# Step driver shared by the five engines: rolled loops replaced by a fully unrolled Python loop

A Trainium2 kernel in raw Bass, reviewed for correctness before it was run.

## The reference

~~~python
import numpy as np
import jax
import jax.numpy as jnp
def _softmax(x, axis=-1):
    return jax.nn.softmax(x, axis=axis)
def _gelu(x):
    return jax.nn.gelu(x, approximate=True)
def _silu(x):
    return jax.nn.silu(x)
def _sigmoid(x):
    return jax.nn.sigmoid(x)
def _layernorm(x, axis=-1, eps=1e-05):
    m = jnp.mean(x, axis=axis, keepdims=True)
    v = jnp.var(x, axis=axis, keepdims=True)
    return (x - m) / jnp.sqrt(v + eps)
def _scatter_add(tgt, idx, src, axis=0):
    return tgt.at[idx].add(src)
def _segment_sum(src, seg, n):
    return jax.ops.segment_sum(src, seg, n)
kernel_name = 'mk_recurrent_d1_jaxref_r8_177ea9'
def setup_inputs(seed: int=0):
    np.random.seed(seed)
    _w = jnp.asarray
    def _L0_attn_setup():
        import jax, jax.numpy as jnp
        import numpy as np
        B_SZ, T, D_IN, H = (8, 128, 128, 128)
        key = jax.random.key(seed)
        ks = jax.random.split(key, 9)
        lim_u = 1.0 / np.sqrt(D_IN)
        return {'x': jax.random.normal(ks[0], (B_SZ, T, D_IN), dtype=jnp.float32), 'W_u': jax.random.uniform(ks[1], (H, D_IN), jnp.float32, -lim_u, lim_u), 'b_u': jax.random.uniform(ks[2], (H,), jnp.float32, -lim_u, lim_u), 'W_g': jax.random.uniform(ks[3], (H, D_IN), jnp.float32, -lim_u, lim_u), 'b_g': jax.random.uniform(ks[4], (H,), jnp.float32, -lim_u, lim_u), 'A': jnp.eye(H, dtype=jnp.float32) * 0.6, 'Bm': jax.random.normal(ks[5], (H, H), dtype=jnp.float32), 'Cm': jax.random.normal(ks[6], (H, H), dtype=jnp.float32), 'D': jax.random.normal(ks[7], (H,), dtype=jnp.float32)}
    _L0_attn_in = _L0_attn_setup()
    def _L0_ffn_setup():
        import jax, jax.numpy as jnp
        import numpy as np
        DIM = 128
        DEPTH = 6
        HEADS = 16
        DIM_HEAD = 64
        WINDOW = 32
        INNER = HEADS * DIM_HEAD
        DIM_INNER = int(DIM * 4 * 2 / 3)
        QK_SCALE = 8.0
        def shift_tokens(t):
            a, s = jnp.split(t, 2, -1)
            s = jnp.pad(s, ((0, 0), (1, 0), (0, 0)))[:, :-1]
            return jnp.concatenate([a, s], -1)
        def l2norm(t):
            return t / jnp.maximum(jnp.linalg.norm(t, axis=-1, keepdims=True), 1e-12)
        def rotate_half(x):
            x1, x2 = jnp.split(x, 2, -1)
            return jnp.concatenate([-x2, x1], -1)
        def rotary_tables(n):
            half = jnp.arange(0, DIM_HEAD, 2, dtype=jnp.float32)
            inv_freq = 1.0 / 10000.0 ** (half / DIM_HEAD)
            t = jnp.arange(n, dtype=jnp.float32)
            freqs = t[:, None] * inv_freq[None, :]
            freqs = jnp.concatenate([freqs, freqs], -1)
            base_scale = (half + 0.4 * DIM_HEAD) / (1.4 * DIM_HEAD)
            power = (t - n // 2) / (WINDOW // 2)
            scale = base_scale[None, :] ** power[:, None]
            scale = jnp.concatenate([scale, scale], -1)
            return (freqs, scale)
        def local_attention(q, k, v):
            b, h, n, d = q.shape
            w = WINDOW
            nw = n // w
            bq = q.reshape(b, h, nw, w, d)
            bk = k.reshape(b, h, nw, w, d)
            bv = v.reshape(b, h, nw, w, d)
            def look(t):
                p = jnp.pad(t, ((0, 0), (0, 0), (1, 0), (0, 0), (0, 0)))
                return jnp.concatenate([p[:, :, :nw], p[:, :, 1:]], axis=3)
            bk2, bv2 = (look(bk), look(bv))
            seq = jnp.arange(n).reshape(nw, w)
            seq_p = jnp.pad(seq, ((1, 0), (0, 0)), constant_values=-1)
            jt = jnp.concatenate([seq_p[:nw], seq_p[1:]], axis=1)
            it = seq[:, :, None]
            jb = jt[:, None, :]
            mask = (it < jb) | (it > jb + w) | (jb == -1)
            sim = jnp.einsum('bhwie,bhwje->bhwij', bq, bk2) * QK_SCALE
            sim = jnp.where(mask, -jnp.finfo(sim.dtype).max, sim)
            attn = jax.nn.softmax(sim, -1)
            out = jnp.einsum('bhwij,bhwje->bhwie', attn, bv2)
            return out.reshape(b, h, n, d)
        def attn_layer(x, Wqkv, qs, ksc, Wo):
            b, n, _ = x.shape
            qkv = x @ Wqkv
            q, k, v = jnp.split(qkv, 3, -1)
            sh = lambda t: t.reshape(b, n, HEADS, DIM_HEAD).transpose(0, 2, 1, 3)
            q, k, v = (sh(q), sh(k), sh(v))
            q = l2norm(q) * qs
            k = l2norm(k) * ksc
            freqs, scale = rotary_tables(n)
            cos, sin = (jnp.cos(freqs), jnp.sin(freqs))
            q = q * cos * scale + rotate_half(q) * sin * scale
            inv = 1.0 / scale
            k = k * cos * inv + rotate_half(k) * sin * inv
            out = local_attention(q, k, v)
            out = out.transpose(0, 2, 1, 3).reshape(b, n, INNER)
            return out @ Wo
        def ffn_layer(x, g, bln, W1, b1, W2, b2):
            mu = x.mean(-1, keepdims=True)
            var = ((x - mu) ** 2).mean(-1, keepdims=True)
            xn = (x - mu) / jnp.sqrt(var + 1e-05) * g + bln
            hg = xn @ W1 + b1
            a, gate = jnp.split(hg, 2, -1)
            return a * jax.nn.gelu(gate, approximate=False) @ W2 + b2
        key = jax.random.key(seed)
        ks = jax.random.split(key, 8)
        B, N = (2, 256)
        init = lambda k, shape: jax.random.normal(k, shape, jnp.float32) * 0.02
        return {'x': jax.random.normal(ks[0], (B, N, DIM), jnp.float32), 'Wqkv': init(ks[1], (DEPTH, DIM, 3 * INNER)), 'q_scale': jnp.ones((DEPTH, DIM_HEAD), jnp.float32), 'k_scale': jnp.ones((DEPTH, DIM_HEAD), jnp.float32), 'Wo': init(ks[2], (DEPTH, INNER, DIM)), 'ln_g': jnp.ones((DEPTH, DIM), jnp.float32), 'ln_b': jnp.zeros((DEPTH, DIM), jnp.float32), 'W1': init(ks[3], (DEPTH, DIM, 2 * DIM_INNER)), 'b1': jnp.zeros((DEPTH, 2 * DIM_INNER), jnp.float32), 'W2': init(ks[4], (DEPTH, DIM_INNER, DIM)), 'b2': jnp.zeros((DEPTH, DIM), jnp.float32)}
    _L0_ffn_in = _L0_ffn_setup()
    _d = {'L0_attn_x': _L0_attn_in['x'], 'L0_attn_W_u': _L0_attn_in['W_u'], 'L0_attn_b_u': _L0_attn_in['b_u'], 'L0_attn_W_g': _L0_attn_in['W_g'], 'L0_attn_b_g': _L0_attn_in['b_g'], 'L0_attn_A': _L0_attn_in['A'], 'L0_attn_Bm': _L0_attn_in['Bm'], 'L0_attn_Cm': _L0_attn_in['Cm'], 'L0_attn_D': _L0_attn_in['D'], 'L0_ffn_Wqkv': _L0_ffn_in['Wqkv'], 'L0_ffn_q_scale': _L0_ffn_in['q_scale'], 'L0_ffn_k_scale': _L0_ffn_in['k_scale'], 'L0_ffn_Wo': _L0_ffn_in['Wo'], 'L0_ffn_ln_g': _L0_ffn_in['ln_g'], 'L0_ffn_ln_b': _L0_ffn_in['ln_b'], 'L0_ffn_W1': _L0_ffn_in['W1'], 'L0_ffn_b1': _L0_ffn_in['b1'], 'L0_ffn_W2': _L0_ffn_in['W2'], 'L0_ffn_b2': _L0_ffn_in['b2']}
    _x0 = _d['L0_attn_x']
    _d['L0_attn_x'] = jax.random.normal(jax.random.fold_in(jax.random.key(seed), 1), (8, 256, 128), dtype=_x0.dtype)
    del _x0
    return _d
def reference(L0_attn_x, L0_attn_W_u, L0_attn_b_u, L0_attn_W_g, L0_attn_b_g, L0_attn_A, L0_attn_Bm, L0_attn_Cm, L0_attn_D, L0_ffn_Wqkv, L0_ffn_q_scale, L0_ffn_k_scale, L0_ffn_Wo, L0_ffn_ln_g, L0_ffn_ln_b, L0_ffn_W1, L0_ffn_b1, L0_ffn_W2, L0_ffn_b2):
    def _L0_attn_ref(x, W_u, b_u, W_g, b_g, A, Bm, Cm, D):
        import jax, jax.numpy as jnp
        import numpy as np
        B_SZ, T, D_IN, H = (8, 128, 128, 128)
        u = jax.nn.gelu(jnp.einsum('btd,hd->bth', x, W_u) + b_u, approximate=False) * jax.nn.sigmoid(jnp.einsum('btd,hd->bth', x, W_g) + b_g)
        uB = jnp.einsum('btd,hd->tbh', u, Bm)
        def step(s, uB_t):
            s = s @ A.T + uB_t
            y = s @ Cm.T + D
            return (s, y)
        s0 = jnp.zeros((x.shape[0], A.shape[0]), dtype=x.dtype)
        _, ys = jax.lax.scan(step, s0, uB)
        return jnp.transpose(ys, (1, 0, 2))
    def _L0_ffn_ref(x, Wqkv, q_scale, k_scale, Wo, ln_g, ln_b, W1, b1, W2, b2):
        import jax, jax.numpy as jnp
        import numpy as np
        DIM = 128
        DEPTH = 6
        HEADS = 16
        DIM_HEAD = 64
        WINDOW = 32
        INNER = HEADS * DIM_HEAD
        DIM_INNER = int(DIM * 4 * 2 / 3)
        QK_SCALE = 8.0
        def shift_tokens(t):
            a, s = jnp.split(t, 2, -1)
            s = jnp.pad(s, ((0, 0), (1, 0), (0, 0)))[:, :-1]
            return jnp.concatenate([a, s], -1)
        def l2norm(t):
            return t / jnp.maximum(jnp.linalg.norm(t, axis=-1, keepdims=True), 1e-12)
        def rotate_half(x):
            x1, x2 = jnp.split(x, 2, -1)
            return jnp.concatenate([-x2, x1], -1)
        def rotary_tables(n):
            half = jnp.arange(0, DIM_HEAD, 2, dtype=jnp.float32)
            inv_freq = 1.0 / 10000.0 ** (half / DIM_HEAD)
            t = jnp.arange(n, dtype=jnp.float32)
            freqs = t[:, None] * inv_freq[None, :]
            freqs = jnp.concatenate([freqs, freqs], -1)
            base_scale = (half + 0.4 * DIM_HEAD) / (1.4 * DIM_HEAD)
            power = (t - n // 2) / (WINDOW // 2)
            scale = base_scale[None, :] ** power[:, None]
            scale = jnp.concatenate([scale, scale], -1)
            return (freqs, scale)
        def local_attention(q, k, v):
            b, h, n, d = q.shape
            w = WINDOW
            nw = n // w
            bq = q.reshape(b, h, nw, w, d)
            bk = k.reshape(b, h, nw, w, d)
            bv = v.reshape(b, h, nw, w, d)
            def look(t):
                p = jnp.pad(t, ((0, 0), (0, 0), (1, 0), (0, 0), (0, 0)))
                return jnp.concatenate([p[:, :, :nw], p[:, :, 1:]], axis=3)
            bk2, bv2 = (look(bk), look(bv))
            seq = jnp.arange(n).reshape(nw, w)
            seq_p = jnp.pad(seq, ((1, 0), (0, 0)), constant_values=-1)
            jt = jnp.concatenate([seq_p[:nw], seq_p[1:]], axis=1)
            it = seq[:, :, None]
            jb = jt[:, None, :]
            mask = (it < jb) | (it > jb + w) | (jb == -1)
            sim = jnp.einsum('bhwie,bhwje->bhwij', bq, bk2) * QK_SCALE
            sim = jnp.where(mask, -jnp.finfo(sim.dtype).max, sim)
            attn = jax.nn.softmax(sim, -1)
            out = jnp.einsum('bhwij,bhwje->bhwie', attn, bv2)
            return out.reshape(b, h, n, d)
        def attn_layer(x, Wqkv, qs, ksc, Wo):
            b, n, _ = x.shape
            qkv = x @ Wqkv
            q, k, v = jnp.split(qkv, 3, -1)
            sh = lambda t: t.reshape(b, n, HEADS, DIM_HEAD).transpose(0, 2, 1, 3)
            q, k, v = (sh(q), sh(k), sh(v))
            q = l2norm(q) * qs
            k = l2norm(k) * ksc
            freqs, scale = rotary_tables(n)
            cos, sin = (jnp.cos(freqs), jnp.sin(freqs))
            q = q * cos * scale + rotate_half(q) * sin * scale
            inv = 1.0 / scale
            k = k * cos * inv + rotate_half(k) * sin * inv
            out = local_attention(q, k, v)
            out = out.transpose(0, 2, 1, 3).reshape(b, n, INNER)
            return out @ Wo
        def ffn_layer(x, g, bln, W1, b1, W2, b2):
            mu = x.mean(-1, keepdims=True)
            var = ((x - mu) ** 2).mean(-1, keepdims=True)
            xn = (x - mu) / jnp.sqrt(var + 1e-05) * g + bln
            hg = xn @ W1 + b1
            a, gate = jnp.split(hg, 2, -1)
            return a * jax.nn.gelu(gate, approximate=False) @ W2 + b2
        for i in range(DEPTH):
            x = attn_layer(shift_tokens(x), Wqkv[i], q_scale[i], k_scale[i], Wo[i]) + x
            x = ffn_layer(shift_tokens(x), ln_g[i], ln_b[i], W1[i], b1[i], W2[i], b2[i]) + x
        return x
    x = L0_attn_x
    xn = _layernorm(x, axis=-1)
    s = _L0_attn_ref(xn, L0_attn_W_u, L0_attn_b_u, L0_attn_W_g, L0_attn_b_g, L0_attn_A, L0_attn_Bm, L0_attn_Cm, L0_attn_D)
    g = _silu(_L0_ffn_ref(xn, L0_ffn_Wqkv, L0_ffn_q_scale, L0_ffn_k_scale, L0_ffn_Wo, L0_ffn_ln_g, L0_ffn_ln_b, L0_ffn_W1, L0_ffn_b1, L0_ffn_W2, L0_ffn_b2))
    x = x + s * g
    return x
_drawn_inputs = setup_inputs
def setup_inputs(seed=0):
    import zlib
    import numpy as np
    out = dict(_drawn_inputs(seed))
    spreads = {'L0_ffn_q_scale': (1.0, 0.6),
     'L0_ffn_k_scale': (1.0, 0.6),
     'L0_ffn_ln_g': (1.0, 0.6),
     'L0_ffn_ln_b': (0.0, 0.8),
     'L0_ffn_b1': (0.0, 0.472),
     'L0_ffn_b2': (0.0, 0.1)}
    factors = {}
    for name, (base, spread) in spreads.items():
        noise = np.random.default_rng([zlib.crc32(name.encode()), seed]).standard_normal(out[name].shape)
        drawn = base * np.exp(spread * noise) if base else spread * noise
        out[name] = jnp.asarray(drawn.astype(out[name].dtype))
    for name, factor in factors.items():
        out[name] = (out[name] * factor).astype(out[name].dtype)
    return out
~~~

## The kernel before

This version passed the check below.

Parts that the change does not touch are left out, as marked.

~~~python
from contextlib import ExitStack
import numpy as np
import concourse.bass as bass
from concourse import mybir
F32 = mybir.dt.float32
F32R = mybir.dt.float32r
BF16 = mybir.dt.bfloat16
I32 = mybir.dt.int32
ALU = mybir.AluOpType
ACT = mybir.ActivationFunctionType
AX_X = mybir.AxisListType.X
P = 128
B, N, D = 8, 256, 128
DEPTH, HEADS, DH, WINDOW = 6, 16, 64, 32
INNER = HEADS * DH
FF = int(D * 4 * 2 / 3)
FCH = [(c * P, min(P, FF - c * P)) for c in range(-(-FF // P))]
NCH = len(FCH)
QK_SCALE = 8.0
STEPS = DEPTH * B
NORMS = 4 * 8
SLOTS = 8
UNITS = STEPS * SLOTS
HP = HEADS // 2
WIN = WINDOW
NW_TOK = N // WIN
KEYS = 2 * WIN
PAD = WINDOW
NT = N // P
WPT = P // WIN
QPS = HEADS // 4
QUADS = STEPS * QPS
T = B * N
TILES = T // P
LOG_N = N.bit_length() - 1
Y_SLOT = 12
L_SS, L_NEWTON, L_SCALE, L_TR = 2, 4, 6, 7
L_V = 6
L_S, L_EXP, L_NORM, L_PT, L_PV = 11, 12, 13, 14, 15
F_WO, F_MID, F_MEAN, F_CENT, F_SQ, F_VAR, F_VCOPY, F_DIAG = 19, 23, 25, 26, 26, 26, 27, 28
F_BC, F_XN, F_AFF, F_W1, F_GEL, F_HID, F_W2, F_END = 28, 29, 31, 32, 32, 33, 34, 35
LEAD = 6
RSQRT_SEED = float(0x5F1FFFF9)
NEWTON = ((0.703952253, 0.703952253 * 2.38924456), (0.5, 1.5))
C_ID, C_MASK, C_TAB = 0, P, P + 4 * KEYS
C_ALL = C_TAB + 4 * NT * DH
R_G, R_B, R_B1A, R_B1G, R_B2 = 0, 1, 2, 2 + NCH, 2 + 2 * NCH
R_ALL = 3 + 2 * NCH
def live(unit, count):
    return 0 <= unit < count if isinstance(unit, int) else True
def unit(s, par, v, lag):
    back = (v - lag) // SLOTS
    return s * SLOTS + v - lag, (v - lag) % SLOTS, s + back, (par + back) % 2
def quad(s, par, v, lag):
    if (v - lag) % 2:
        return -1, 0, s, par
    back = (v - lag) // SLOTS
    k = (v - lag) % SLOTS // 2
    return (s + back) * QPS + k, k, s + back, (par + back) % 2
def batch(s, par, v, lag):
    back = (v - lag) // SLOTS
    here = (v - lag) % SLOTS == 0 and live(s + back, STEPS)
    return (s + back if here else None), (par + back) % 2
def v_units(s, v, lag):
    return upto(s * (SLOTS // 2) + (v - lag) // 2 + 1, STEPS * (SLOTS // 2))
def pv_units(s, v):
    return upto(s * QPS + (v - L_PV) // 2 + 1, QUADS)
def s_units(s, v):
    return upto(s * QPS + (v - L_S) // 2 + 1, QUADS)
def upto(count, most):
    return min(count, most) if isinstance(count, int) else count
def wait(eng, sem, count):
    if not isinstance(count, int) or count > 0:
        eng.wait_ge(sem, count)
def in_fill(s, v, end):
    return 2 * (s * SLOTS + v) + end if isinstance(s, int) else 10 ** 6
def scan_pieces():
    pieces = []
    ups = [(r, 2 ** (r + 1) - 1, N >> (r + 1)) for r in range(LOG_N)]
    downs = [(r, 3 * 2 ** r - 1, (N >> (r + 1)) - 1) for r in reversed(range(LOG_N - 1))]
    for r, first, count in ups + downs:
        nb = min(B, 512 // count)
        pieces += [(r, 2 ** r, first, count, b0, nb) for b0 in range(0, B, nb)]
    return pieces
def all_steps(eng, step):
    for s in range(LEAD):
        step(s, s % 2, s % B)
    with eng.Fori(0, DEPTH - 1) as l:
        for i in range(LEAD, LEAD + B):
            step(B * l + i, i % 2, i % B)
    with eng.Fori(((DEPTH - 1) * B + LEAD) // 2, STEPS // 2) as j:
        step(2 * j, 0, None)
        step(2 * j + 1, 1, None)
    for s in range(STEPS, STEPS + LEAD):
        step(s, s % 2, None)
def gated_mix_kernel(nc, x, rec_w, rec_b, wqkv, wo, w1, w2, params, qk_scales, consts, y_spill, out):
    with ExitStack() as ctx:
        def sb(name, shape, dt=F32):
            return ctx.enter_context(nc.sbuf_tensor(name, shape, dt))
        def sem(name):
            return ctx.enter_context(nc.semaphore(name))
        cst = sb("cst", [P, C_ALL])
        ident = cst[:, C_ID:C_ID + P]
        ident_bf = sb("ident_bf", [P, P], BF16)
        mask_bf = sb("mask_bf", [P, 4 * KEYS], BF16)
        mean_w = sb("mean_w", [P, P])
        ones = sb("ones", [P, P])
        scales = sb("scales", [P, 2, DH])
        wq_sb = sb("wq_sb", [P, 3 * INNER])
        wo_sb = sb("wo_sb", [P, HP, D])
        w1_sb = sb("w1_sb", [P, 2 * FF])
        w2_sb = sb("w2_sb", [P, NCH, D])
        prm = sb("prm", [P, R_ALL])
        xT = sb("xT", [P, B, N])
        x_sh = sb("x_sh", [P, 2, N])
        table = sb("table", [P, 2, 2, NT, DH])
        sq = sb("sq", [P, 4, 512])
        t12 = sb("t12", [P, 8, 2, 512])
        ss = sb("ss", [P, 2, NORMS])
        rn = sb("rn", [P, 2, NORMS])
        minus_half = sb("minus_half", [P, NT])
        var = sb("var", [P, NT])
        rstd = sb("rstd", [P, NT])
        QT = sb("QT", [P, 2, HP, N])
        KT = sb("KT", [P, 2, HP, PAD + N])
        V = sb("V", [P, 2, NW_TOK, HP * DH])
        v_tok = sb("v_tok", [P, NT, INNER])
        mx = sb("mx", [P, QPS, 8])
        sm = sb("sm", [P, QPS, 8])
        rs = sb("rs", [P, QPS, 8])
        E = sb("E", [P, QPS, 512])
        PT = sb("PT", [P, 2, 4, P])
        OT = sb("OT", [P, 2, HP, N])
        xm = sb("xm", [P, 2, N])
        xs = sb("xs", [P, N])
        xc = sb("xc", [P, N])
        xq = sb("xq", [P, N])
        diag = xq[:, :].rearrange("p (t q) -> p t q", t=NT)
        hid = sb("hid", [P, NCH, N])
        x_tok = V[:, 0, 0:4, :].rearrange("p a b -> p (a b)").rearrange("p (t d) -> p t d", d=D)
        o_tok = V[:, 0, 4:8, :].rearrange("p a b -> p (a b)").rearrange("p (t d) -> p t d", d=D)
        U = V[:, 1, 0:4, :].rearrange("p a b -> p (a b)")
        yT = OT[:, 1, :, :]
        y_back = V[:, 1, 0:4, :].rearrange("p a b -> p (a b)").rearrange("p (b n) -> p b n", b=B)
        G = V[:, 1, 4:8, :].rearrange("p a b -> p (a b)")
        Z = U.rearrange("p (b n) -> p b n", b=B)
        rw = E[:, 0:2, :].rearrange("p a k -> p (a k)")[:, 0:6 * P].rearrange("p (a n) -> p a n", n=P)
        rb = sb("rb", [P, 3])
        powers = OT[:, 1, :, :].rearrange("p a b -> p (a b)").rearrange("p (r a n) -> p r a n", a=2, n=P)
        stats = sb("stats", [P, TILES, 6])
        mv = sb("mv", [P, TILES, 2])
        rst = sb("rst", [P, TILES])
        eps = sb("eps", [P, 1])
        def bank(name, count=1):
            return ctx.enter_context(nc.psum_tensor(name, [P, count, 512], F32))
        S2, O2, F2 = bank("S2", 2), bank("O2", 2), bank("F2", 2)
        QK_ps = bank("QKb")[:, 0, :]
        VT_ps = bank("VTb")[:, 0, :]
        PT_ps = S2[:, 0, :]
        V_ps = S2[:, 1, :]
        F_ps = [F2[:, 0, :], F2[:, 1, :]]
        nw_x, nw_t = (O2[:, 0, N + NORMS * i:N + NORMS * (i + 1)] for i in range(2))
        banks = [S2[:, 0, :], S2[:, 1, :], O2[:, 0, :], O2[:, 1, :], F_ps[0], F_ps[1], QK_ps, VT_ps]
        in_x, in_rec, in_cst, in_scl = sem("in_x"), sem("in_rec"), sem("in_cst"), sem("in_scl")
        in_wo, in_ffn = sem("in_wo"), sem("in_ffn")
        in_qk = [sem(f"in_qk{c}") for c in range(4)]
        in_v = [sem(f"in_v{c}") for c in range(2)]
        set_pool, set_dve = sem("set_pool"), sem("set_dve")
        st_done, mv_done, sd_done, ln_done, lnT_ready, xT_done = (
            sem("st_done"), sem("mv_done"), sem("sd_done"), sem("ln_done"), sem("lnT_ready"), sem("xT_done"))
        rec_mm, rec_act, u_done, uB_ready, Z_done, pow_ready, pow_done, yT_done = (
            sem("rec_mm"), sem("rec_act"), sem("u_done"), sem("uB_ready"), sem("Z_done"), sem("pow_ready"),
            sem("pow_done"), sem("yT_done"))
        scan_ready = sem("scan_ready")
        x_staged, tab_done = sem("x_staged"), sem("tab_done")
        qk_ready, sq_done, t12_done, ss_done = sem("qk_ready"), sem("sq_done"), sem("t12_done"), sem("ss_done")
        add_done, nw_seq, qk_norm = sem("add_done"), sem("nw_seq"), sem("qk_norm")
        tr_ready, tr_evac, v_ready, v_evac = sem("tr_ready"), sem("tr_evac"), sem("v_ready"), sem("v_evac")
        v_moved = [sem(f"v_moved{c}") for c in range(4)]
        y_saved, in_y = sem("y_saved"), sem("in_y")
        zeroed = sem("zeroed")
        s_ready, max_done, sub_done, exp_done = sem("s_ready"), sem("max_done"), sem("sub_done"), sem("exp_done")
        sum_done, rs_done, p_norm = sem("sum_done"), sem("rs_done"), sem("p_norm")
        pt_ready, pt_evac, o_ready, o_evac = sem("pt_ready"), sem("pt_evac"), sem("o_ready"), sem("o_evac")
        wo_ready, mean_ready, var_ready, bc_ready, w1_ready, w2_ready = (
            sem("wo_ready"), sem("mean_ready"), sem("var_ready"), sem("bc_ready"), sem("w1_ready"), sem("w2_ready"))
        mid_done, xs_done, cent_done, xq_done = (
            sem("mid_done"), sem("xs_done"), sem("cent_done"), sem("xq_done"))
        var_copied, rstd_done, diag_done, xr_done, xn_done, gel_done, hid_done, ff_final = (
            sem("var_copied"), sem("rstd_done"), sem("diag_done"), sem("xr_done"), sem("xn_done"), sem("gel_done"), sem("hid_done"),
            sem("ff_final"))
        g_done, prod_done, oT_ready, o_done, stored = (
            sem("g_done"), sem("prod_done"), sem("oT_ready"), sem("o_done"), sem("stored"))
        in_x2 = sem("in_x2")
        BANK_WO, BANK_MEAN, BANK_VAR = F_ps[0], F_ps[0], F_ps[0]
        BANK_BC, BANK_W2 = F_ps[1], F_ps[1]
        BANK_W1 = [F_ps[1], F_ps[0], F_ps[1]]
        NW_OPS = 2 + 3 * len(NEWTON)
        QK_COLS = [kind * INNER + 512 * half for half in range(2) for kind in range(2)]
        V_COLS = [2 * INNER + 512 * c for c in range(2)]
        def v_moves(tile):
            own = [(w, WIN, WIN * (w % WPT)) for w in range(WPT * tile, WPT * (tile + 1))]
            prev = [(w + 1, 0, WIN * (w % WPT)) for w in range(WPT * tile, WPT * (tile + 1)) if w + 1 < NW_TOK]
            return own + prev
        def moved(st, c):
            return st * len(v_moves(c // 2)) * 16
        def newton_count(st, half):
            return (2 * st + half + 1) * NW_OPS
        def newtons_begun(s, v):
            return upto(2 * s + (v - L_NEWTON) // 4 + 1, 2 * STEPS) * NW_OPS
        SCAN = scan_pieces()
        def scan_z(piece, back):
            _, k, first, count, b0, nb = piece
            t0 = first - back
            return Z[:, b0:b0 + nb, t0:t0 + 2 * k * (count - 1) + 1:2 * k]
        def scan_bank(i, piece):
            count, nb = piece[3], piece[5]
            return banks[2 + i % 4][:, 0:nb * count].rearrange("p (b n) -> p b n", b=nb)
        block = ctx.enter_context(nc.Block())
        @block.sync
        def _(sp):
            sp.dma_start(x_tok, x.rearrange("b (t p) d -> p (b t) d", p=P)).then_inc(in_x, 16)
            sp.dma_start(cst[:, :], consts).then_inc(in_cst, 16)
            sp.dma_start(rw[:, :, :], rec_w).then_inc(in_rec, 16)
            sp.dma_start(rb[:, :], rec_b).then_inc(in_rec, 16)
            sp.dma_start(scales[:, :, :], qk_scales[0]).then_inc(in_scl, 16)
            for c, col in enumerate(QK_COLS):
                sp.dma_start(wq_sb[:, col:col + 512], wqkv[0, :, col:col + 512]).then_inc(in_qk[c], 16)
            for c, col in enumerate(V_COLS):
                sp.dma_start(wq_sb[:, col:col + 512], wqkv[0, :, col:col + 512]).then_inc(in_v[c], 16)
            sp.dma_start(wo_sb[:, :, :], wo[0]).then_inc(in_wo, 16)
            sp.dma_start(w1_sb[:, :], w1[0]).then_inc(in_ffn, 16)
            sp.dma_start(w2_sb[:, :, :], w2[0]).then_inc(in_ffn, 16)
            sp.dma_start(prm[:, :], params[0]).then_inc(in_ffn, 16)
            def load_layer(s, v, b_):
                last, l = (s, (s + 1) // B) if b_ == B - 1 else (s - 1 - b_, s // B)
                slot = ((b_ + 1) % B) * SLOTS + v
                for c, col in enumerate(QK_COLS):
                    unit_ = 4 * (c // 2) + 2 + c % 2
                    if slot == unit_ + 1:
                        wait(sp, qk_ready, last * SLOTS + unit_ + 1)
                        sp.dma_start(wq_sb[:, col:col + 512],
                                     wqkv[bass.ds(l, 1)].rearrange("o p n -> (o p) n")[:, col:col + 512])\
                          .then_inc(in_qk[c], 16)
                for c, col in enumerate(V_COLS):
                    if slot == L_V + 4 + 2 * c + 1:
                        wait(sp, v_ready, last * (SLOTS // 2) + 2 + c + 1)
                        sp.dma_start(wq_sb[:, col:col + 512],
                                     wqkv[bass.ds(l, 1)].rearrange("o p n -> (o p) n")[:, col:col + 512])\
                          .then_inc(in_v[c], 16)
                if slot == 1:
                    wait(sp, tab_done, l * 2)
                    sp.dma_start(scales[:, :, :], qk_scales[bass.ds(l, 1)].rearrange("o p c d -> (o p) c d"))\
                      .then_inc(in_scl, 16)
                if slot == F_WO + 4:
                    wait(sp, wo_ready, l * B)
                    sp.dma_start(wo_sb[:, :, :], wo[bass.ds(l, 1)].rearrange("o p h n -> (o p) h n")).then_inc(in_wo, 16)
                if slot == F_END + 1:
                    wait(sp, ff_final, l * B)
                    sp.dma_start(w1_sb[:, :], w1[bass.ds(l, 1)].rearrange("o p n -> (o p) n")).then_inc(in_ffn, 16)
                    sp.dma_start(w2_sb[:, :, :], w2[bass.ds(l, 1)].rearrange("o p c n -> (o p) c n"))\
                      .then_inc(in_ffn, 16)
                    sp.dma_start(prm[:, :], params[bass.ds(l, 1)].rearrange("o p n -> (o p) n")).then_inc(in_ffn, 16)
            def step(s, par, b_):
                for v in range(SLOTS):
                    if b_ is not None and not isinstance(s, int):
                        load_layer(s, v, b_)
                    if isinstance(s, int) and s * SLOTS + v == Y_SLOT:
                        sp.wait_ge(yT_done, 4)
                        sp.dma_start(y_spill, yT).then_inc(y_saved, 16)
                    u, vv, st, pr = unit(s, par, v, L_V)
                    if live(u, UNITS) and vv % 2 == 0:
                        c = vv // 2
                        tile, head = c // 2, c % 2
                        if vv == 0:
                            wait(sp, o_ready, (st - 1) * QPS)
                            wait(sp, zeroed, st + 1 if isinstance(st, int) and st < 2 else 2)
                        wait(sp, v_evac, v_units(st, vv, 0))
                        for w, to, row in v_moves(tile):
                            sp.dma_start(V[64 * head + to:64 * head + to + WIN, pr, w, :],
                                         v_tok[row:row + WIN, tile, 512 * head:512 * (head + 1)])\
                              .then_inc(v_moved[c], 16)
            all_steps(sp, step)
            sp.wait_ge(o_ready, QUADS)
            sp.dma_start(x_tok, x.rearrange("b (t p) d -> p (b t) d", p=P)).then_inc(in_x2, 16)
            sp.wait_ge(y_saved, 16)
            sp.dma_start(y_back, y_spill).then_inc(in_y, 16)
            for c in range(4):
                sp.wait_ge(o_done, c + 1)
                sp.dma_start(out[2 * c:2 * c + 2].rearrange("b (t p) d -> p (b t) d", p=P),
                             o_tok[:, 4 * c:4 * c + 4, :]).then_inc(stored, 16)
            sp.wait_ge(stored, 64)
        @block.tensor
        def _(pe):
            pe.wait_ge(in_cst, 16)
# ... lines 296 to 303 left out
            def square(r, out_):
                if r > 1:
                    pe.wait_ge(pow_done, r - 1)
                at, a_ = (rw[:, 3, :], rw[:, 2, :]) if r == 1 else (powers[:, r - 1, 0, :], powers[:, r - 1, 1, :])
                pe.matmul(out_[:, 0:P], a_, at, start=True, stop=True)
                pe.matmul(out_[:, P:2 * P], at, a_, start=True, stop=True).then_inc(pow_ready, 1)
# ... lines 310 to 324 left out
            def recurrence(i):
                if i < len(SCAN):
                    r, b0 = SCAN[i][0], SCAN[i][4]
                    pe.wait_ge(Z_done, 4 + i - (b0 > 0))
                    pe.matmul(scan_bank(i, SCAN[i]), rw[:, 3, :] if r == 0 else powers[:, r, 0, :],
                              scan_z(SCAN[i], SCAN[i][1]), start=True, stop=True).then_inc(scan_ready, 1)
                elif i < len(SCAN) + 4:
# ... lines 332 to 339 left out
            def project(out_, pr, tile, col):
                return pe.matmul(out_, x_sh[:, pr, P * tile:P * (tile + 1)], wq_sb[:, col:col + 512],
                                 start=True, stop=True)
            def step(s, par, b_):
                for v in range(SLOTS):
                    g = s * SLOTS + v
# ... lines 346 to 454 left out
                    if f is not None:
                        if pr == 0:
                            wait(pe, in_ffn, (f // B + 1) * 48)
                        wait(pe, xn_done, f + 1)
                        wait(pe, mid_done, upto(f + 2, STEPS))
                        ff_w1(f, pr, [0, 1])
                    f, pr = batch(s, par, v, F_HID)
                    if f is not None:
                        ff_w1(f, pr, [2])
            def ff_w1(f, par, chunks):
                for r_ in chunks:
# ... lines 466 to 470 left out
                    pe.matmul(fb[0:w, N:2 * N], w1_sb[:, FF + c0:FF + c0 + w], xc[:, :],
                              start=True, stop=True).then_inc(w1_ready, 1)
            all_steps(pe, step)
            for c in range(4):
                pe.wait_ge(prod_done, c + 1)
# ... lines 476 to 480 left out
        def _(act):
# ... lines 482 to 497 left out
            def stage(s, par):
                b = s % B
                src = xT[:, b, :] if isinstance(s, int) else xT[:, bass.ds(b, 1), :].rearrange("p o n -> p (o n)")
                act.copy(x_sh[0:64, par, :], src[0:64, :]).then_inc(x_staged, 1)
                act.copy(x_sh[64:P, par, 1:N], src[64:P, 0:N - 1]).then_inc(x_staged, 1)
            act.wait_ge(xT_done, 4)
            act.wait_ge(set_pool, 4)
            stage(0, 0)
            def step(s, par, b_):
                for v in range(SLOTS):
                    g = s * SLOTS + v
                    if v == 5 and live(s + 1, STEPS):
                        wait(act, qk_ready, s * SLOTS)
                        wait(act, v_ready, s * (SLOTS // 2))
# ... lines 512 to 517 left out
                    if live(u, UNITS):
                        half, tile, kind = vv // 4, (vv // 2) % 2, vv % 2
                        wait(act, tr_ready, u + 1)
                        if vv % 4 == 0:
                            wait(act, s_ready, (st - 2) * QPS + 2 * (half + 1))
                        to, at = (QT, P * tile) if kind == 0 else (KT, PAD + P * tile)
                        act.copy(to[:, pr, 4 * half:4 * half + 4, at:at + P],
                                 VT_ps.rearrange("p (i q) -> p i q", i=4)).then_inc(tr_evac, 1)
# ... lines 526 to 568 left out
            def gelus(f, par, chunks):
                for r_ in chunks:
                    w = FCH[r_][1]
                    wait(act, w1_ready, f * NCH + r_ + 1)
                    act.activation(hid[0:w, r_, :], BANK_W1[r_][0:w, N:2 * N], ACT.Gelu,
                                   bias=prm[0:w, R_B1G + r_:R_B1G + r_ + 1]).then_inc(gel_done, 1)
            all_steps(act, step)
            for c in range(4):
                act.wait_ge(ff_final, STEPS - 6 + 2 * c)
                act.activation(xT[:, 2 * c:2 * c + 2, :], xT[:, 2 * c:2 * c + 2, :], ACT.Silu).then_inc(g_done, 1)
        @block.vector
        def _(dve):
# ... lines 581 to 615 left out
            def recurrence(i):
# ... lines 617 to 621 left out
                elif i < len(SCAN) + 4:
                    c = i - len(SCAN)
                    dve.wait_ge(scan_ready, i + 1)
                    dve.tensor_scalar(yT.rearrange("p b n -> p (b n)")[:, 512 * c:512 * (c + 1)], F_ps[c % 2][:, :],
                                      rb[:, 2:3], None, ALU.add).then_inc(yT_done, 1)
            def step(s, par, b_):
                if b_ == 0:
                    wait(dve, in_scl, (s // B + 1) * 16)
# ... lines 630 to 635 left out
                for v in range(SLOTS):
# ... lines 637 to 645 left out
                    if f is not None:
                        b = f % B
                        xb = xT[:, b, :] if isinstance(f, int) else \
                            xT[:, bass.ds(b, 1), :].rearrange("p o n -> p (o n)")
                        wait(dve, wo_ready, f + 1)
# ... lines 651 to 738 left out
            def finish(f, par):
                b = f % B
                xb = xT[:, b, :] if isinstance(f, int) else xT[:, bass.ds(b, 1), :].rearrange("p o n -> p (o n)")
                wait(dve, w2_ready, f + 1)
                wait(dve, mid_done, f + 1)
                dve.scalar_tensor_tensor(out=xb, in0=BANK_W2[:, 0:N], scalar=prm[:, R_B2:R_B2 + 1],
                                         in1=xm[:, par, :], op0=ALU.add, op1=ALU.add).then_inc(ff_final, 1)
            all_steps(dve, step)
            dve.wait_ge(in_y, 16)
            for c in range(4):
# ... lines 749 to 757 left out
        def _(pool):
# ... lines 759 to 765 left out
            def zero_first_keys(pr):
                if pr == 0:
                    pool.wait_ge(lnT_ready, 4)
                else:
                    pool.wait_ge(yT_done, 4)
                pool.memset(V[:, pr, 0, :], 0.0).then_inc(zeroed, 1)
            zero_first_keys(0)
            def step(s, par, b_):
                for v in range(SLOTS):
                    g = s * SLOTS + v
# ... lines 776 to 799 left out
                    if live(g, UNITS):
                        wait(pool, t12_done, g + 1)
                        w = t12[:, v, 0, :].rearrange("p (h c d) -> p h c d", h=8, c=2)
                        pool.tensor_tensor(w, w, t12[:, v, 1, :].rearrange("p (h c d) -> p h c d", h=8, c=2)[:, :, ::-1, :],
                                           ALU.add).then_inc(add_done, 1)
            all_steps(pool, step)
def shape_constants():
    c = np.zeros((P, C_ALL), np.float32)
# ... lines 808 to 811 left out
    for ct in range(4):
        ok = allowed & ((k >= WIN) | (tok >= WIN)) if ct % 2 == 0 else allowed
        c[:, C_MASK + KEYS * ct:C_MASK + KEYS * (ct + 1)] = np.where(ok, 0.0, -1e30)
    half = np.arange(0, DH, 2, dtype=np.float32)
# ... lines 816 to 829 left out
def kernel(**inputs):
    import concourse.bacc as bacc
    from concourse.bass_utils import run_bass_kernel_spmd
    i = {k: np.asarray(v) for k, v in inputs.items()}
    def cols(a, n):
        a = np.concatenate([a, np.zeros((DEPTH, n * P - a.shape[1]), a.dtype)], 1)
        return a.reshape(DEPTH, n, P).transpose(0, 2, 1)
    qs, ks = i["L0_ffn_q_scale"], i["L0_ffn_k_scale"]
    wqkv = i["L0_ffn_Wqkv"]
    wv = wqkv[:, :, 2 * INNER:].reshape(DEPTH, D, HP, 2, DH).transpose(0, 1, 3, 2, 4).reshape(DEPTH, D, INNER)
    w2 = i["L0_ffn_W2"]
    w2 = np.concatenate([w2, np.zeros((DEPTH, NCH * P - FF, D), w2.dtype)], 1)
    b1 = i["L0_ffn_b1"]
    arrays = {
# ... lines 844 to 847 left out
        "wqkv": np.concatenate([wqkv[:, :, :2 * INNER], wv], 2),
        "wo": i["L0_ffn_Wo"].reshape(DEPTH, QPS, 2, 2, DH, D).transpose(0, 2, 4, 1, 3, 5).reshape(DEPTH, P, HP, D),
        "w1": i["L0_ffn_W1"],
        "w2": w2.reshape(DEPTH, NCH, P, D).transpose(0, 2, 1, 3),
        "params": np.concatenate([cols(i["L0_ffn_ln_g"], 1), cols(i["L0_ffn_ln_b"], 1), cols(b1[:, :FF], NCH),
                                  cols(b1[:, FF:], NCH), cols(i["L0_ffn_b2"], 1)], 2),
        "qk_scales": np.broadcast_to(np.stack([qs, ks], 1)[:, None], (DEPTH, P, 2, DH)),
        "consts": shape_constants(),
    }
    arrays = {k: np.ascontiguousarray(v) for k, v in arrays.items()}
    nc = bacc.Bacc("TRN2", target_bir_lowering=False, num_devices=1)
    aps = {k: nc.dram_tensor(f"in_{k}", v.shape, mybir.dt.from_np(v.dtype), kind="ExternalInput").ap()
           for k, v in arrays.items()}
    out = nc.dram_tensor("out", i["L0_attn_x"].shape, F32, kind="ExternalOutput").ap()
    y_spill = nc.dram_tensor("y_spill", (P, B, N), F32, kind="Internal").ap()
# ... lines 863 to 867 left out
~~~

## The change

Each engine walks the same 48 steps plus six drain steps through `all_steps`. The previous driver used a static prologue, a dynamic `Fori` over layers, a second `Fori` for the end and a static drain. This version unrolls everything in Python, so every step number, batch index, parity and semaphore target is a constant at build time. That removes loop control and register-computed waits and addresses, in exchange for a longer instruction stream.

~~~diff
--- before.py
+++ after.py
@@ -82,18 +82,10 @@
         nb = min(B, 512 // count)
         pieces += [(r, 2 ** r, first, count, b0, nb) for b0 in range(0, B, nb)]
     return pieces
 def all_steps(eng, step):
-    for s in range(LEAD):
-        step(s, s % 2, s % B)
-    with eng.Fori(0, DEPTH - 1) as l:
-        for i in range(LEAD, LEAD + B):
-            step(B * l + i, i % 2, i % B)
-    with eng.Fori(((DEPTH - 1) * B + LEAD) // 2, STEPS // 2) as j:
-        step(2 * j, 0, None)
-        step(2 * j + 1, 1, None)
-    for s in range(STEPS, STEPS + LEAD):
-        step(s, s % 2, None)
+    for s in range(STEPS + LEAD):
+        step(s, s % 2, s % B if s < STEPS else None)
 def gated_mix_kernel(nc, x, rec_w, rec_b, wqkv, wo, w1, w2, params, qk_scales, consts, y_spill, out):
     with ExitStack() as ctx:
         def sb(name, shape, dt=F32):
             return ctx.enter_context(nc.sbuf_tensor(name, shape, dt))
~~~

## The check

The check is the build for the chip, then a run in the instruction-level simulator with its race detector on. The run must end, and the outputs must be finite and agree with the reference within bounds. The ways it can end:

A. it passes
B. a data race: two accesses to the same memory (SBUF, PSUM or DRAM) that nothing orders, a PSUM bank conflict among them
C. a semaphore race: a wait that different increments can meet, or an increment or clear that is not ordered with a wait and can change what the wait sees
D. deadlock or hang: instructions wait on each other for ever, whether the build finds the cycle, the simulator stops, or the run times out
E. NaN or inf turns up in an output or on the way
F. wrong values: finite, but they differ from the reference by more than the check allows
G. a read of memory that was never written or still holds another tile's data, or an access out of bounds
H. the build refuses the kernel: no space, an operand or instruction that the hardware rules do not allow, or a check of the builder such as low-precision accumulation
I. the chip stops the program with an error

## The review, before the run

The edit touches only `all_steps`, but every engine's `step(s, par, b_)` inspects the type of `s`. The main risk is therefore code that used the type to tell which phase it was in.

**Weight reloads on the sync queue (least trusted).**
- The initial loads fetch layer 0 only. They add 16 to `in_scl`, to each `in_qk[c]` and `in_v[c]`, and to `in_wo`, and 48 to `in_ffn`.
- Layers 1 to 5 come only from `load_layer`, which is called under `if b_ is not None and not isinstance(s, int):`.
- Before the change, steps 6 to 45 ran inside `with eng.Fori(0, DEPTH - 1) as l:` with symbolic `s = B * l + i`. The guard was true there and false in the prologue and the drain.
- Now `for s in range(STEPS + LEAD)` makes `s` a Python int on all 54 trips, so the guard is false every time. No reload DMA is emitted.

**Counts against waits.**
- DVE runs `if b_ == 0: wait(dve, in_scl, (s // B + 1) * 16)`. At s = 0 it needs 16 and gets it.
- At s = 8, b_ = 0 and it needs 32. The increment that should supply this is the `slot == 1` load in step 7, where b_ = 7 gives slot = 0 + v. It is gone, so `in_scl` stays at 16 for ever.
- PE runs `wait(pe, in_ffn, (f // B + 1) * 48)`. For f = 8 it needs 96, and only 48 increments exist. The `in_qk`, `in_v` and `in_wo` totals also stop at layer 0's values.
- No other visible code increments these semaphores.

**How the stall spreads.**
- DVE stops at the top of step 8, so it produces nothing more for the other engines.
- SP then cannot meet its per-step waits, and `sp.wait_ge(o_ready, QUADS)` needs 192 quads. The output stores are never reached.

**Could stale weights give wrong values first?** Steps 0 to 7 use layer 0's weights, which are correct. The DVE wait blocks before any layer 1 tables are built, and PE's visible FFN wait blocks before layer 1 FFN weights are used. A finite wrong result would need the run to finish, which it cannot.

**Other places where an int `s` changes behaviour.**
- `in_fill`: an int gives 2·(8s+v)+end, at least 96 from s = 6. `SCAN` has 9 up pieces and 8 down pieces, and four `yT` pieces follow, 21 in all. The recurrence guards bound the index, so no extra piece appears. Safe.
- `Y_SLOT` = 12 matches once, at s = 1, v = 4. The spill is still issued once.
- `live` and `upto` now clip to the true totals, which do not bind in the middle of the run. Safe.
- `xT[:, b, :]` with a constant `b` names the same bytes as the `bass.ds(b, 1)` view.
- Parity is `s % 2` as before. The old loops gave the same, because B is even and the second loop starts at 46.
- `b_` for steps 46 and 47 changes from None to 6 and 7. DVE's visible test is `b_ == 0`, and SP's guard is false anyway.
- Semaphores are cumulative, and the visible loops contain no reset that unrolling would drop. No new race is apparent before step 8.
- On-chip tensors, shapes and dtypes are unchanged. The unrolled program is longer, but nothing shown suggests a build limit.

**What a repair needs.** The guard should name the phase, for example `LEAD <= s < (DEPTH - 1) * B + LEAD`. Dropping the type test alone would be wrong: step 47 would compute layer (47+1)//8 = 6, past the six layers. Steps 0 to 5 would also fall into the reload path for layer 0.

Chances: A 2%, B 1%, C 1%, D 92%, E 1%, F 1%, G 1%, H 1%, I 0%.

Forecast: D

## The result

The version deadlocked.

~~~text
DeadlockException: Deadlock detected!
simulate(): machine quiescent with 12 timeline(s) still parked — deadlock:
  core 0 I-23020: parked on SemWait { wait: SyncWait { sync_type: semaphore, id: 131, ant_name: Some("qk_ready"), wait_mode: sem_ge_imm, wait_value: Some(65), wait_reg: None }, receive_overhead_ns: 4 }
  core 0 I-28148: parked on SemWait { wait: SyncWait { sync_type: semaphore, id: 103, ant_name: Some("in_scl"), wait_mode: sem_ge_imm, wait_value: Some(32), wait_reg: None }, receive_overhead_ns: 7 }
  core 0 I-28149: parked on DeviceAcquire { device: Engine { engine: DVE, component: WAIT_STAGE }, role: OTHER, parts: DeviceParts { mask: 65535, mode: 0 } }
  core 0 I-28151: parked on DeviceAcquire { device: Engine { engine: DVE, component: WAIT_STAGE }, role: OTHER, parts: DeviceParts { mask: 65535, mode: 0 } }
  core 0 I-28154: parked on DeviceAcquire { device: Engine { engine: DVE, component: WAIT_STAGE }, role: OTHER, parts: DeviceParts { mask: 65535, mode: 0 } }
  core 0 I-331: parked on SemWait { wait: SyncWait { sync_type: semaphore, id: 141, ant_name: Some("v_evac"), wait_mode: sem_ge_imm, wait_value: Some(30), wait_reg: None }, receive_overhead_ns: 0 }
  core 0 I-33751: parked on SemWait { wait: SyncWait { sync_type: semaphore, id: 133, ant_name: Some("t12_done"), wait_mode: sem_ge_imm, wait_value: Some(65), wait_reg: None }, receive_overhead_ns: 35 }
  core 0 I-33753: parked on DeviceAcquire { device: Engine { engine: Pool, component: WAIT_STAGE }, role: OTHER, parts: DeviceParts { mask: 65535, mode: 0 } }
  core 0 I-33755: parked on DeviceAcquire { device: Engine { engine: Pool, component: WAIT_STAGE }, role: OTHER, parts: DeviceParts { mask: 65535, mode: 0 } }
  core 0 I-33757: parked on DeviceAcquire { device: Engine { engine: Pool, component: WAIT_STAGE }, role: OTHER, parts: DeviceParts { mask: 65535, mode: 0 } }
  core 0 I-33759: parked on DeviceAcquire { device: Engine { engine: Pool, component: WAIT_STAGE }, role: OTHER, parts: DeviceParts { mask: 65535, mode: 0 } }
  core 0 I-4693: parked on SemWait { wait: SyncWait { sync_type: semaphore, id: 106, ant_name: Some("in_qk0"), wait_mode: sem_ge_imm, wait_value: Some(32), wait_reg: None }, receive_overhead_ns: 12 }
  Core 0: DVE is stuck at I-28148 (TensorTensor, kernel.py:624): in_scl (Sem103) is 16 and must be >= 32. Everything found on this core that adds to it has run; SP I-56 (DMACopy, kernel.py:218) is the last in program order.
[cut]
~~~

## The repair

A later version passed the same check. Against the failing version:

~~~diff
--- before.py
+++ after.py
@@ -249,19 +249,19 @@
                     sp.dma_start(wo_sb[:, :, :], wo[bass.ds(l, 1)].rearrange("o p h n -> (o p) h n")).then_inc(in_wo, 16)
                 if slot == F_END + 1:
                     wait(sp, ff_final, l * B)
                     sp.dma_start(w1_sb[:, :], w1[bass.ds(l, 1)].rearrange("o p n -> (o p) n")).then_inc(in_ffn, 16)
                     sp.dma_start(w2_sb[:, :, :], w2[bass.ds(l, 1)].rearrange("o p c n -> (o p) c n"))\
                       .then_inc(in_ffn, 16)
                     sp.dma_start(prm[:, :], params[bass.ds(l, 1)].rearrange("o p n -> (o p) n")).then_inc(in_ffn, 16)
             def step(s, par, b_):
                 for v in range(SLOTS):
-                    if b_ is not None and not isinstance(s, int):
+                    if LEAD <= s < LEAD + (DEPTH - 1) * B:
                         load_layer(s, v, b_)
                     if isinstance(s, int) and s * SLOTS + v == Y_SLOT:
                         sp.wait_ge(yT_done, 4)
                         sp.dma_start(y_spill, yT).then_inc(y_saved, 16)
                     u, vv, st, pr = unit(s, par, v, L_V)
                     if live(u, UNITS) and vv % 2 == 0:
                         c = vv // 2
                         tile, head = c // 2, c % 2
                         if vv == 0:
~~~

## Why

**The fault.** The SP queue reloads weights only through `load_layer`, and `load_layer` sits behind this guard:

`if b_ is not None and not isinstance(s, int):`

In the earlier driver, steps 6 to 45 ran inside `with eng.Fori(0, DEPTH - 1) as l:` and passed a symbolic `B * l + i`. There, "not an int", together with a `b_` that is not None, stood for "in the layer loop". The new driver runs `for s in range(STEPS + LEAD):`, so `s` is an int on all 54 trips. `load_layer` is never called, and only the layer 0 loads in front of `step` remain.

**The arithmetic.** The first `qk_scales[0]` load gives `in_scl` 16. DVE executes `wait(dve, in_scl, (s // B + 1) * 16)` when `b_ == 0`. At s = 0 that asks for 16, and at s = 8 it asks for 32.

The second 16 should come from SP at s = 7, v = 1: b_ = 7 gives slot = v, so `if slot == 1:` holds. That DMA was not emitted. The tool says the same: `in_scl` "is 16 and must be >= 32", and everything found on the core that adds to it has run.

The wait on `in_qk0` for 32 is a second, independent stop with the same cause. Its reload belongs at SP s = 7, v = 3 (unit_ = 2, slot 3).

**Order in code.** SP is parked on `v_evac` >= 30. From `v_units(st, vv, 0)` that is 7·4 + 2//2 + 1, so st = 7 and vv = 2. With `L_V` = 6 this is g = 64, which is s = 8, v = 0. SP had therefore already gone past step 7, where both reloads should stand. No holder stands later in the code and no cycle is needed: the awaited increments do not exist.

The other stops lie at the same boundary. Pool's `wait(pool, t12_done, g + 1)` with 65 is g = 64. `qk_ready` 65 is one more than eight steps of eight units. The entries on `WAIT_STAGE` are DVE and Pool instructions that have not got into their engine's wait stage.

**The repair.** The single changed line, `if LEAD <= s < LEAD + (DEPTH - 1) * B:`, names the phase by number, 6 <= s < 46. The slots that load anything run from 1 to 36, so loads fall at b_ = 7, 0, 1 and 3 (no load has a slot from 24 to 31, which is b_ = 2): steps 7, 8, 9 and 11, then 15, 16, 17 and 19, up to 39, 40, 41 and 43.

That is five reloads, for layers 1 to 5. `in_scl` ends at 96, which is what s = 40 asks for, and `in_ffn` ends at 6·48 = 288.

Both bounds matter:
- Without the upper one, step 47 (b_ = 7) would load layer (47 + 1)//8 = 6, which does not exist.
- Without the lower one, steps 0, 1 and 3 would reload parts of layer 0 and add surplus increments.

No run of either variant is shown.

This is a cure, not a silencing. The waits are unchanged, and the DMAs that both raise the semaphores and bring the weights are back. The repaired version keeps the unrolled driver and passes, so the unrolling itself was sound. `in_fill`, `Y_SLOT`, `live`, `upto` and the new `b_` at steps 46 and 47 have no part in the fault.

**Not settled.** The line of the `in_qk0` wait, the engine behind the `qk_ready` wait and the engine that raises `v_evac` lie in omitted lines, and the tool's output is cut. Which of the two starved waits parked first in time is not shown.

## On a chip

It would hang on a chip too: the missing DMAs are missing from the emitted program, so `in_scl` could never reach 32. This rests on the code and on the Trainium skill page "Debugging Trainium Hangs", which lists unsatisfiable semaphore waits among the causes of kernel hangs; no chip run is shown.

## The review in hindsight

The forecast was right, and so was the cause. The deciding step was to ask which code used the type of `s` to tell phases apart. That led to the guard in front of `load_layer` and to the count "At s = 8, b_ = 0 and it needs 32", which is the tool's own number. It also closed the rival outcome, stale weights, by showing that the waits block first, and its proposed guard has the same bounds as the repair.

One emphasis was off. "How the stall spreads" derives everything from DVE's stop, and for PE the review leans on the `in_ffn` wait. That wait for f = 8 would come only at s = 12, v = 0, if its lag, which stands in an omitted line, is `F_W1` = 32. The run shows a wait on `in_qk0` starved independently at its own 32. Its line is omitted, and the review did say that the `in_qk` totals stop at layer 0's values.

## What to carry to other kernels

When a rolled loop is unrolled in Python, search every callee for tests such as `isinstance(s, int)` that used the symbolic index to mean "inside the loop", because they can change their answer silently. Replace each with a numeric range, and check both ends of it. Then recount each DMA semaphore over the whole run: initial loads plus reloads against the largest wait. A wait that needs one more increment than is ever emitted hangs without any cycle.
